# A change to a kernel

A Trainium2 kernel in raw Bass. Each change is traced through the code before it is run; then its result is given, and at the end why.

## The inputs

From the reference program:

~~~python
kernel_name = 'mk_sandwich_d2_jaxref_r8_2efd0b'
~~~

The reference program's inputs, by name, type and shape:

~~~text
L0_attn_x: float32 [8, 256, 128]
L0_attn_Wq: float32 [128, 128]
L0_attn_bq: float32 [128]
L0_attn_Wk: float32 [128, 128]
L0_attn_bk: float32 [128]
L0_attn_Wv: float32 [128, 128]
L0_attn_bv: float32 [128]
L0_attn_Wo: float32 [128, 128]
L0_attn_bo: float32 [128]
L0_attn_J_attn: float32 [16, 8, 8]
L0_attn_lambda_attn: float32 []
L0_ffn_wg: float32 [64, 128]
L0_ffn_shared_w1: float32 [768, 128]
L0_ffn_shared_w2: float32 [128, 384]
L0_ffn_expert_w1: float32 [64, 768, 128]
L0_ffn_expert_w2: float32 [64, 128, 384]
L1_attn_ln_g: float32 [128]
L1_attn_ln_b: float32 [128]
L1_attn_sq_w: float32 [128, 128]
L1_attn_sq_b: float32 [128]
L1_attn_srw_w: float32 [128, 128]
L1_attn_srw_b: float32 [128]
L1_attn_res_scale: float32 [1]
L1_attn_in_proj_w: float32 [128, 512]
L1_attn_conv_w: float32 [256, 4]
L1_attn_conv_b: float32 [256]
L1_attn_x_proj_w: float32 [256, 40]
L1_attn_dt_w: float32 [8, 256]
L1_attn_dt_b: float32 [256]
L1_attn_A_log: float32 [256, 16]
L1_attn_D: float32 [256]
L1_attn_out_proj_w: float32 [256, 128]
L1_ffn_router_w: float32 [128, 8]
L1_ffn_up_w: float32 [7, 128, 512]
L1_ffn_gate_w: float32 [7, 128, 512]
L1_ffn_down_w: float32 [7, 512, 128]
L1_ffn_shared_up_w: float32 [128, 512]
L1_ffn_shared_gate_w: float32 [128, 512]
L1_ffn_shared_down_w: float32 [512, 128]
~~~

## The kernel

This version passes the check below. Parts that the changes do not touch are left out, as marked.

~~~python
from contextlib import ExitStack, contextmanager
import concourse.bass as bass
from concourse import mybir
F32 = mybir.dt.float32
BF16 = mybir.dt.bfloat16
I32 = mybir.dt.int32
ALU = mybir.AluOpType
ACT = mybir.ActivationFunctionType
AX = mybir.AxisListType
P = 128
NB, S, E = 8, 256, 128
TOK = NB * S
NT = TOK // P
TPB = S // P
CH = 512
NCH = TOK // CH
TPC = CH // P
# ... lines 18 to 21 left out
    def sem(name):
        taken.append(nc.alloc_semaphore(prefix + name))
        return taken[-1]
# ... lines 25 to 27 left out
class Steps:
    def __init__(self, eng, sem, passes=None):
        self.eng, self.sem, self.n, self.passes = eng, sem, 0, passes
    def __call__(self, ins):
        ins.then_inc(self.sem, 1)
        self.n = self.n + 1
        return ins
    def wait(self):
        self.eng.wait_ge(self.sem, self.n)
        if self.passes is not None and not isinstance(self.n, int):
            self.eng.sem_inc(self.passes, 1)
    def then(self, ins):
        self(ins)
        self.wait()
def per_row(ap, n):
    return ap.unsqueeze(2).to_broadcast([ap.shape[0], ap.shape[1], n])
class Norms:
    def __init__(self, sb, sem, n):
# ... lines 46 to 48 left out
        self.half = sb("ln_half", [P, TPC])
        self.stats_ready, self.rstd_ready = sem("ln_stats_ready"), sem("ln_rstd_ready")
        self.half_ready = sem("ln_half_ready")
    def statistics(self, dve, step, k, c, src):
        tiles = range(c * TPC, (c + 1) * TPC)
        for t in tiles:
            step(dve.bn_stats(self.moments[:, k, t, :], src[:, t, :]))
        step.wait()
        for t in tiles:
            a = dve.bn_aggr(self.mean_var[:, k, t, :], self.moments[:, k, t, :])
        a.then_inc(self.stats_ready, 1)
    def apply(self, dve, k, c, src, dst):
        dve.wait_ge(self.rstd_ready, k * NCH + c + 1)
        for t in range(c * TPC, (c + 1) * TPC):
            a = dve.tensor_scalar(dst[:, t, :], src[:, t, :], self.mean_var[:, k, t, 0:1], self.rstd[:, k, t:t + 1],
                                  ALU.subtract, ALU.mult)
        return a
    def rows(self, dve, step, k, src, dst, done):
        for c in range(NCH):
            self.statistics(dve, step, k, c, src)
        for c in range(NCH):
            self.apply(dve, k, c, src, dst).then_inc(done, 1)
    def residual(self, dve, step, k, c, src, X, done):
        step.then(self.apply(dve, k, c, src, src))
        at = slice(c * TPC, (c + 1) * TPC)
        dve.tensor_tensor(X[:, at], X[:, at], src[:, at], ALU.add).then_inc(done, 1)
    def prepare(self, pool):
        pool.memset(self.half[:], -0.5).then_inc(self.half_ready, 1)
    def roots(self, pool, step, k):
        pool.wait_ge(self.half_ready, 1)
        for c in range(NCH):
            at = slice(c * TPC, (c + 1) * TPC)
# ... lines 81 to 83 left out
            pool.tensor_tensor(self.rstd[:, k, at], self.var_eps[:, k, at], self.half[:], ALU.pow
                               ).then_inc(self.rstd_ready, 1)
H, D = 16, 8
PARTS = 3
BLOCKS = 6
FEAT = 2 * D
# ... lines 90 to 93 left out
HU = H // 2
RING = HU
UNITS = 2 * NB
SLOTS = 6
AHEAD = 4
def attention(nc, io, X, ident, results):
    with ExitStack() as ctx:
        def sb(name, shape, dt=F32):
            return ctx.enter_context(nc.sbuf_tensor(name, shape, dt))
        def psum(name, shape, dt=F32):
            return ctx.enter_context(nc.psum_tensor(name, shape, dt))
        sem = ctx.enter_context(semaphores(nc, "a_"))
        w = sb("a_w", [P, 5, E])
        vec = sb("a_vec", [P, 4])
        rowb = sb("a_rowb", [P, 2, E])
        Hn = sb("a_hn", [P, NT, E])
        Y = sb("a_y", [P, NT, E])
        hT = sb("a_hT", [P, TOK])
        TQ = sb("a_tq", [P, TOK])
        S4 = sb("a_s4", [P, 4, TOK])
        V = sb("a_v", [P, NT, H, D + 1])
        part = sb("a_part", [P, AHEAD, 2 * PARTS, 2, S], BF16)
        rest = sb("a_rest", [P, 2, 2, 2, S])
        QS = [sb(f"a_qs{i}", [KALL, HU, S], BF16) for i in range(SLOTS)]
        KS = [sb(f"a_ks{i}", [KALL, HU, S], BF16) for i in range(SLOTS)]
        mx = sb("a_mx", [P, 2, TPB, HU])
        mr = sb("a_mr", [P, TPB, HU])
# ... lines 121 to 123 left out
        identB = sb("a_identB", [P, P], BF16)
        PT = sb("a_pt", [P, RING, TPB, S])
        Vb = sb("a_vb", [P, 2, TPB, H, 32])
        OU = sb("a_ou", [P, 2, 2, S])
        rden = sb("a_rden", [P, 2, 2, TPB, 4])
        O = sb("a_o", [P, TPB, E])
        OT = sb("a_ot", [P, S])
        zero = sb("a_zero", [P, ZW])
        ps1 = [psum(f"a_s1_{i}", [P, TPB, S]) for i in range(2)]
        ps2 = [psum(f"a_s2_{i}", [P, TPB, S]) for i in range(2)]
        pso = [psum(f"a_po{i}", [P, 2, S]) for i in range(2)]
        pst = psum("a_pt_", [P, 2, TPB, P])
# ... lines 136 to 149 stand in the diff
        v_psum, v_ready, v_ones = sem("v_psum"), sem("v_ready"), sem("v_ones")
        first_split, split_ready = sem("first_split"), sem("split_ready")
        stack_ready = [sem(f"stack{i}") for i in range(SLOTS)]
        vb_ready = sem("vb_ready")
        rows_psum, rows_maxed = sem("rows_psum"), sem("rows_maxed")
        k_ready, max_rows = sem("k_ready"), sem("max_rows")
        parts_ready, maxT_psum, maxT_ready = sem("parts_ready"), sem("maxT_psum"), sem("maxT_ready")
        cols_psum, exp_ready, pv_done = sem("cols_psum"), sem("exp_ready"), sem("pv_done")
        ou_ready, ot_psum = sem("ou_ready"), sem("ot_psum")
# ... lines 159 to 161 left out
        dve_step, act_step, pool_step = sem("dve_step"), sem("act_step"), sem("pool_step")
        NLOAD = 12
        block = ctx.enter_context(nc.Block())
        def piece(b, c):
            return part[:, b % AHEAD, c:2 * PARTS - c:2 * PARTS - 1 - 2 * c]
        def split_first(eng, step, b):
            src = S4[:, :, b * S:(b + 1) * S].rearrange("p (k a) t -> p k a t", k=2)
            step.then(eng.tensor_copy(piece(b, 0), src))
            step.then(eng.tensor_tensor(rest[:, b % 2], src, piece(b, 0), ALU.subtract))
        def split_rest(eng, step, b):
            step.then(eng.tensor_copy(piece(b, 1), rest[:, b % 2]))
# ... lines 173 to 188 stand in the diff
            def bounce_out(b):
                if b == 0:
                    sp.wait_ge(first_split, 1)
                else:
                    sp.wait_ge(split_ready, b)
                sp.dma_start(bounce[b:b + 1].rearrange("b c f t -> f (b c) t"),
                             part[:, b % AHEAD].rearrange("p c a t -> p (c a) t")).then_inc(bounced[b % AHEAD], 16)
            def stack(u):
                q, (b, hh) = u % SLOTS, divmod(u, 2)
                if u >= SLOTS:
                    sp.wait_ge(cols_psum, (u - SLOTS + 1) * HU)
                sp.wait_ge(bounced[b % AHEAD], 16 * (b // AHEAD + 1))
                src = bounced_rows[b, :, hh]
                at = 0
                for n in (3 * FEAT, 2 * FEAT, FEAT):
                    for dst, rows in ((QS, slice(0, n)), (KS, slice(KROWS - n, KROWS))):
                        sp.dma_start(dst[q][at:at + n].rearrange("r h t -> r (h t)"), src[rows]
# ... lines 206 to 217 left out
                    bounce_out(b + 1)
                stack(2 * b)
                stack(2 * b + 1)
            for n in range(per_batch * NB):
                sp.dma_start(cleared_rows[n:n + 1].rearrange("n p x -> (n p) x"), zero[:]).then_inc(cleared, 16)
            sp.wait_ge(cleared, 16 * per_batch * NB)
        @block.gpsimd
        def _(pool):
            step = Steps(pool, pool_step)
# ... lines 227 to 235 stand in the diff
                pool.tensor_copy(Vb[:, b % 2, :, :, 0:D + 1], V[:, b * TPB:(b + 1) * TPB]).then_inc(vb_ready, 1)
                pool.wait_ge(vb_ready, b + 1)
            def selects(q):
                pool.tensor_copy(KS[q][KROWS:KALL], per_row(selF[KROWS:KALL], S)).then_inc(k_ready, 1)
                pool.wait_ge(k_ready, q + 1)
            def spread_max(u):
                pool.wait_ge(maxT_ready, u + 1)
                if u >= SLOTS:
                    pool.wait_ge(cols_psum, (u - SLOTS + 1) * HU)
# ... lines 245 to 274 stand in the diff
                if b + 1 < NB:
                    spread_max(2 * b + 2)
                if more:
                    split_rest(pool, step, b + AHEAD).then_inc(split_ready, 1)
                    pool.wait_ge(split_ready, b + AHEAD)
# ... lines 280 to 306 stand in the diff
            def transposed(b):
                act.wait_ge(oT_psum, b + 1)
                act.activation(OT[:], psm[:, 0:S], ACT.Copy).then_inc(oT_ready, 1)
            def copy_max(u, hh):
                act.wait_ge(maxT_psum, u + 1)
                if u > 1:
                    act.wait_ge(max_rows, u - 1)
                act.activation(mT[hh][KROWS:KALL], psm[0:MROWS, 0:S], ACT.Copy).then_inc(maxT_ready, 1)
            def one(b):
                for hh in range(2):
                    u = 2 * b + hh
                    first = u == 0
                    for h in range(HU):
# ... lines 320 to 322 left out
                        act.activation(PT[:, h], ps2[h % 2][:], ACT.Exp).then_inc(exp_ready, 1)
# ... lines 324 to 326 left out
                            evacuate(u - 1, 1 - hh)
                        if h == 7 and hh == 0 and b:
                            transposed(b - 1)
            step.wait()
            copy_max(0, 0)
            for b in range(NB):
                one(b)
            evacuate(UNITS - 1, 1)
            transposed(NB - 1)
# ... lines 336 to 343 stand in the diff
                dve.wait_ge(v_psum, c + 1)
                dve.tensor_tensor(V[:, c * TPC:(c + 1) * TPC, :, 0:D],
                                  ps1[c % 2][:].rearrange("p a (t h d) -> p (a t) h d", h=H, d=D),
                                  rowb[:, 0, :].rearrange("p (h d) -> p h d", d=D).unsqueeze(1)
                                  .to_broadcast([P, TPC, H, D]), ALU.add).then_inc(v_ready, 1)
                if c == 0:
                    dve.wait_ge(qj_ready, 1)
                    split_first(dve, step, 0)
                    split_rest(dve, step, 0).then_inc(first_split, 1)
            def maxima(u, hh, h):
                dve.wait_ge(rows_psum, u * HU + h + 1)
                dve.tensor_reduce(mx[:, hh, :, h], ps1[h % 2][:], AX.X, ALU.max, negate=True).then_inc(rows_maxed, 1)
            def split_max(u, hh):
                dve.wait_ge(rows_maxed, (u + 1) * HU)
# ... lines 358 to 366 stand in the diff
                src = pst[:].rearrange("p g t (h c) -> p g t h c", c=32)
                dve.reciprocal(rden[:, hh], src[:, :, :, :, D]).then_inc(den_ready, 1)
                dve.wait_ge(den_ready, u + 1)
                for g in range(2):
                    m = dve.tensor_tensor(
                        O[:].rearrange("p t (g h d) -> p g t h d", g=4, d=D)[:, 2 * hh + g],
                        src[:, g, :, :, 0:D], rden[:, hh, g].unsqueeze(3).to_broadcast([P, TPB, 4, D]), ALU.mult)
                m.then_inc(o_ready, 1)
            def project(b):
                dve.wait_ge(y_psum, b + 1)
                dve.tensor_tensor(Y[:, b * TPB:(b + 1) * TPB],
                                  psm[:, S:2 * S].rearrange("p (t e) -> p t e", e=E),
                                  rowb[:, 1:2, :].to_broadcast([P, TPB, E]), ALU.add).then_inc(y_ready, 1)
# ... lines 380 to 399 left out
            for c in range(NCH - 1):
                norms.statistics(dve, step, 1, c, Y)
            normalise(UNITS - 1, 1)
            norms.residual(dve, step, 1, 0, Y, X, x_done)
            norms.residual(dve, step, 1, 1, Y, X, x_done)
            project(NB - 1)
            norms.residual(dve, step, 1, 2, Y, X, x_done)
            dve.wait_ge(y_ready, NB)
            norms.statistics(dve, step, 1, NCH - 1, Y)
            norms.residual(dve, step, 1, NCH - 1, Y, X, x_done)
# ... lines 410 to 423 stand in the diff
                    pe.matmul((qbank, kbank)[n][c % 2], w[:, n, :], hT[:, at],
# ... lines 425 to 434 stand in the diff
                pe.matmul(psm[:], w[:, 4, :], TQ[:, at], start=True, stop=True).then_inc(qj_psum, 1)
            def by_rows(u, h):
                q = u % SLOTS
                if h == 0:
                    pe.wait_ge(stack_ready[q], 16 * 6 * (u // SLOTS + 1))
                if u or h > 1:
                    pe.wait_ge(rows_maxed, u * HU + h - 1)
                for it in range(TPB):
                    m = pe.matmul(ps1[h % 2][:, it], QS[q][0:KROWS, h, it * P:(it + 1) * P],
                                  KS[q][0:KROWS, h, :], start=True, stop=True)
                m.then_inc(rows_psum, 1)
            def by_columns(u, h):
                q = u % SLOTS
                if u or h > 1:
# ... lines 449 to 454 stand in the diff
                m.then_inc(cols_psum, 1)
            def pv(u, hh, s, g):
                pe.wait_ge(exp_ready, u * HU + 4 * g + 4)
                if g == 0 and u > 1:
                    pe.wait_ge(ou_ready, u - 1)
                for jt in range(TPB):
                    for k in range(4):
                        m = pe.matmul(pso[hh][32 * k:32 * k + 32, g, :], Vb[:, s, jt, HU * hh + 4 * g + k, :],
                                      PT[:, 4 * g + k, jt, :], start=(jt == 0), stop=(jt == TPB - 1))
                m.then_inc(pv_done, 1)
            def max_transposed(u, hh):
                pe.wait_ge(parts_ready, u + 1)
                for it in range(TPB):
                    m = pe.matmul(psm[0:MROWS, it * P:(it + 1) * P], mp[hh][:, it].rearrange("p c h -> p (c h)"),
                                  identB[:], start=True, stop=True)
                m.then_inc(maxT_psum, 1)
            def to_rows(u, hh):
# ... lines 472 to 474 left out
                for g in range(2):
                    for it in range(TPB):
                        m = pe.transpose(pst[:, g, it, :], OU[:, hh, g, it * P:(it + 1) * P], ident[:])
                m.then_inc(ot_psum, 1)
            def o_transposed(b):
                pe.wait_ge(o_ready, 2 * b + 2)
                for it in range(TPB):
                    m = pe.transpose(psm[:, it * P:(it + 1) * P], O[:, it, :], ident[:])
# ... lines 483 to 486 left out
                    m = pe.matmul(psm[:, S + it * P:S + (it + 1) * P], OT[:, it * P:(it + 1) * P], w[:, 3, :],
                                  start=True, stop=True)
                m.then_inc(y_psum, 1)
            pe.wait_ge(v_ready, NCH)
            pe.wait_ge(qj_ready, NCH)
            pe.wait_ge(qk_ready, 2 * NCH)
            for h in range(HU):
                by_rows(0, h)
# ... lines 495 to 501 stand in the diff
                    u = 2 * b + hh
                    pe.wait_ge(vb_ready, b + 1)
                    for h in range(HU):
                        by_columns(u, h)
                        if u + 2 < UNITS:
                            by_rows(u + 2, h)
                        if h == 1 and u + 1 < UNITS:
                            if hh == 0 and b > 1:
# ... lines 510 to 540 left out
ROWW = E + NE
# ... lines 542 to 549 left out
def route(nc, io, X, ident, rows, slots, tab, ST, W1, W2):
    with ExitStack() as ctx:
        def sb(name, shape, dt=F32):
            return ctx.enter_context(nc.sbuf_tensor("r_" + name, shape, dt))
        def psum(name, shape, dt=F32):
            return ctx.enter_context(nc.psum_tensor("r_" + name, shape, dt))
        sem = ctx.enter_context(semaphores(nc, "r_"))
        Hn = sb("hn", [P, NT, E])
        hT = sb("hT", [P, TOK])
# ... lines 559 to 574 left out
        flat_slots = sb("flat", [NSLOT // P, P])
# ... lines 576 to 582 left out
        loaded, prefetched = sem("loaded"), sem("prefetched")
        norms, normed = Norms(sb, sem, 1), sem("normed")
        hT_psum, hT_ready = sem("hT_psum"), sem("hT_ready")
# ... lines 586 to 597 left out
        def _(sp):
            for dst, src in ((wg, "wgT"), (w1, "sw1T")):
                sp.dma_start(dst[:], io[src]).then_inc(loaded, 16)
# ... lines 601 to 603 left out
            out = rows.rearrange("(t p) c -> p t c", p=P)
            sp.wait_ge(normed, NCH)
            sp.dma_start(out[:, :, 0:E], Hn[:]).then_inc(rows_out, 16)
# ... lines 607 to 616 left out
        def _(pool):
            step = Steps(pool, pool_step)
# ... lines 619 to 634 left out
        def _(act):
            for c in range(NCH):
                act.wait_ge(hT_psum, c + 1)
                act.activation(hT[:, c * CH:(c + 1) * CH], pt[c % 2][:], ACT.Copy).then_inc(hT_ready, 1)
            act.wait_ge(centred, 1)
            act.activation(R[:], G[:], ACT.Exp).then_inc(exp_ready, 1)
            for c in range(NCH):
                for j in range(FT):
# ... lines 643 to 647 left out
                    act.activation(linear[:, n % 2], pairs[n % 2][1][:], ACT.Copy).then_inc(silu_ready, 1)
                act.wait_ge(down_psum, c + 1)
                act.activation(ST[:, c * CH:(c + 1) * CH], pd[:], ACT.Copy).then_inc(down_read, 1)
        @block.vector
        def _(dve):
            v = dve
            step = Steps(dve, dve_step)
            norms.rows(dve, step, 0, X, Hn, normed)
# ... lines 656 to 673 left out
            flat = "p t e -> p (t e)"
            step.then(v.tensor_tensor_scan(C[:].rearrange(flat), one[:].to_broadcast([P, NT * NE]),
                                           M[:].rearrange(flat), 0.0, ALU.mult, ALU.add))
# ... lines 677 to 680 left out
            step.then(v.tensor_copy(keyT[:], pl[:].rearrange(flat)))
# ... lines 682 to 700 left out
            def join(n, early, dst):
                rows_ = slice(0, n)
# ... lines 703 to 710 left out
                for b in range(CAP_BITS):
                    at = slice(SHIFT - 2 ** b, SHIFT - 2 ** b + CAP)
# ... lines 713 to 721 left out
            step.then(v.tensor_scalar(dest[:], keys, -1.0, float(NZ), ALU.mult, ALU.add))
            step(v.tensor_copy(tab[:, :, 1, :], dest[:]))
            step.wait()
            step.then(v.tensor_scalar(dest[:], dest[:], float(NZ - 1), None, ALU.min))
# ... lines 726 to 728 left out
        def _(pe):
            pe.wait_ge(loaded, 16 * 3)
            for c in range(NCH):
                pe.wait_ge(normed, c + 1)
                if c >= 2:
                    pe.wait_ge(hT_ready, c - 1)
                for j in range(TPC):
                    t = pe.transpose(pt[c % 2][:, j * P:(j + 1) * P], Hn[:, c * TPC + j, :], ident[:])
                t.then_inc(hT_psum, 1)
            pe.wait_ge(hT_ready, NCH)
            for t in range(NT):
                m = pe.matmul(pl[:, t, :], hT[:, t * P:(t + 1) * P], wg[:], start=True, stop=True)
            m.then_inc(logits_psum, 1)
            for c in range(NCH):
                at = slice(c * CH, (c + 1) * CH)
                for j in range(FT):
# ... lines 745 to 747 left out
                    pe.matmul(pairs[n % 2][0][:], w1[:, FF + j * P:FF + (j + 1) * P], hT[:, at],
                              start=True, stop=True)
                    pe.matmul(pairs[n % 2][1][:], w1[:, j * P:(j + 1) * P], hT[:, at],
                              start=True, stop=True).then_inc(up_psum, 1)
                if c == 1:
                    pe.wait_ge(key_ready, 1)
                    flat = pl[:].rearrange("p t e -> p (t e)")
                    for j in range(NT // 2):
                        m = pe.transpose(flat[:, j * P:(j + 1) * P], key[:, j].rearrange("p h e -> p (h e)"), ident[:])
# ... lines 757 to 765 left out
            pe.transpose(pd[:, 0:NSLOT // P], flat_slots[:], ident[0:NSLOT // P, 0:NSLOT // P]).then_inc(slots_psum, 1)
def experts(nc, io, ident, rows, results, tab, W1, W2):
    with ExitStack() as ctx:
        def sb(name, shape, dt=F32):
            return ctx.enter_context(nc.sbuf_tensor("e_" + name, shape, dt))
        def psum(name, shape, dt=F32):
            return ctx.enter_context(nc.psum_tensor("e_" + name, shape, dt))
        sem = ctx.enter_context(semaphores(nc, "e_"))
# ... lines 774 to 786 left out
        loaded = [sem("loaded0"), sem("loaded1")]
# ... lines 788 to 806 left out
        def _(pool):
            def gather(g):
# ... lines 809 to 812 left out
                for c in range(GC):
                    pool.indirect_dma_start(G[s][:, c, :], None, rows,
# ... lines 815 to 834 left out
        def _(act):
            def turned(g, s):
                act.wait_ge(in_psum, g + 1)
                act.activation(GT[s % 2][:], pt[:, 0:GC].rearrange("p c r -> p (c r)"), ACT.Copy).then_inc(in_ready, 1)
# ... lines 839 to 844 left out
            def downs(g, j, first):
# ... lines 846 to 848 left out
                act.activation(D_[:, 2 * j * CAP:(2 * j + 2) * CAP], pd[j][:].rearrange("p e c -> p (e c)"),
                               ACT.Copy).then_inc(down_ready, 1)
            turned(0, 0)
            silus(0, 0, True)
            def one(g, s, k):
                first, last = g == 0, g == NG - 1
                for e in range(GE):
                    if not (last and e == 3):
                        silus(g if e < 3 else g + 1, (e + 1) % GE, first and e < 3)
                    if e == 2 and not last:
                        turned(g + 1, s + 1)
# ... lines 860 to 898 left out
        def _(pe):
            def turn(g, s, k):
                pe.wait_ge(gathered[s], 16 * GC * (k + 1))
                for c in range(GC):
                    m = pe.transpose(pt[:, c, :], G[s][:, c, 0:E], ident[:])
                m.then_inc(in_psum, 1)
            def up(g, s, k, e, first):
# ... lines 906 to 912 left out
                at = slice(e * CAP, (e + 1) * CAP)
# ... lines 914 to 929 left out
            def turn_out(g):
                pe.wait_ge(down_ready, 2 * g + 2)
                for c in range(GC):
                    m = pe.transpose(pt[:, c, :], D_[:, c * P:(c + 1) * P], ident[:])
                m.then_inc(out_psum, 1)
            turn(0, 0, 0)
            up(0, 0, 0, 0, True)
            def one(g, s, k):
                first, last = g == 0, g == NG - 1
                after = (s + 1) % SLOTS_G, k + (s + 1) // SLOTS_G
                for e in range(GE):
# ... lines 941 to 945 left out
                    if e == 2 and not last:
                        if not first:
                            pe.wait_ge(out_ready, g)
                        turn(g + 1, *after)
# ... lines 950 to 955 left out
def combine(nc, io, X, ident, results, ST):
    with ExitStack() as ctx:
        def sb(name, shape, dt=F32):
            return ctx.enter_context(nc.sbuf_tensor("c_" + name, shape, dt))
        sem = ctx.enter_context(semaphores(nc, "c_"))
        norms = Norms(sb, sem, 1)
# ... lines 962 to 964 left out
        ps = [ctx.enter_context(nc.psum_tensor(f"c_ps{i}", [P, TPC, E], F32)) for i in range(NCH)]
        loaded = [sem(f"loaded{t}") for t in range(NT)]
        summed, sums_read, x_done = sem("summed"), sem("sums_read"), sem("x_done")
# ... lines 968 to 975 left out
        def _(pe):
            for c in range(NCH):
                for j in range(TPC):
                    t = c * TPC + j
                    if t % 2 == 0:
                        pe.wait_ge(loaded[t], 16)
                        for k in range(TOPK):
                            pe.matmul(ps[c][:, j, :], ident[:], Z[:, t, k, :], start=(k == 0), stop=False)
                    m = pe.matmul(ps[c][:, j, :], ST[:, t * P:(t + 1) * P], ident[:], start=(t % 2 == 1), stop=True)
                m.then_inc(summed, 1)
        @block.gpsimd
        def _(pool):
            step = Steps(pool, pool_step)
# ... lines 989 to 991 left out
        def _(act):
            for c in range(NCH):
                act.wait_ge(summed, c + 1)
                act.activation(Y[:, c * TPC:(c + 1) * TPC], ps[c][:], ACT.Copy).then_inc(sums_read, 1)
        @block.vector
        def _(dve):
            step = Steps(dve, dve_step)
            def residual(c):
                norms.residual(dve, step, 0, c, Y, X, x_done)
            for c in range(NCH):
                for t in range(c * TPC + 1, (c + 1) * TPC, 2):
# ... lines 1003 to 1006 left out
                tiles = Y[:, c * TPC:(c + 1) * TPC].rearrange("p (t two) e -> p t two e", two=2)
                step.then(dve.tensor_tensor(tiles[:, :, 1], tiles[:, :, 1],
                                            odd[:, c * TPC // 2:(c + 1) * TPC // 2], ALU.add))
                norms.statistics(dve, step, 0, c, Y)
# ... lines 1011 to 1023 left out
def mamba(nc, io, X, ident, brows):
    with ExitStack() as ctx:
        def sb(name, shape, dt=F32):
            return ctx.enter_context(nc.sbuf_tensor("m_" + name, shape, dt))
        def psum(name, shape, dt=F32):
            return ctx.enter_context(nc.psum_tensor("m_" + name, shape, dt))
        sem = ctx.enter_context(semaphores(nc, "m_"))
# ... lines 1031 to 1038 left out
        vec = sb("vec", [P, 16])
# ... lines 1040 to 1060 left out
        vecs = {"g": 0, "b": 1, "sq_b": 2, "srw_b": 3, "scale": 4, "conv_b": 6, "dt_b": 8, "D": 10}
        def col(name, i=0):
            return vec[:, vecs[name] + i:vecs[name] + i + 1]
        loaded, vec_loaded, factor_ready = sem("loaded"), sem("vec_loaded"), sem("factor_ready")
        norms, n2_ready, x_done = Norms(sb, sem, 2), sem("n2_ready"), sem("x_done")
# ... lines 1066 to 1085 left out
        dve_step, pool_step, act_step = sem("dve_step"), sem("pool_step"), sem("act_step")
        block = ctx.enter_context(nc.Block())
        NLOAD, NVEC = 9, 11
# ... lines 1089 to 1111 left out
        def _(sp):
            for dst, src in ((sq, "sq_w"), (srw, "srw_w"), (win, "in_proj_w"), (wdt, "dt_w")):
                sp.dma_start(dst[:], io[src]).then_inc(loaded, 16)
# ... lines 1115 to 1117 left out
            sp.dma_start(wconv[:], io["conv_wT"][:, 0:P].unsqueeze(0).to_broadcast([P, DC, P])).then_inc(loaded, 16)
            sp.dma_start(taps[:], io["conv_w"][P:DI]).then_inc(loaded, 16)
            sp.wait_ge(loaded, 16 * NLOAD)
# ... lines 1121 to 1123 left out
            def spread_b(p):
# ... lines 1125 to 1128 left out
                sp.dma_start(Bs[p % BRING][:], brows[g * BG:(g + 1) * BG, c * CH:(c + 1) * CH].unsqueeze(0)
                             .to_broadcast([P, BG, CH])).then_inc(b_loaded[p % BRING], 16)
            def spread_c(p):
# ... lines 1132 to 1134 left out
                sp.dma_start(Cs[p % 2][:], brows[last:last + 1, c * CH:(c + 1) * CH].to_broadcast([P, CH])
# ... lines 1136 to 1148 left out
        def _(pool):
            step = Steps(pool, pool_step)
# ... lines 1151 to 1153 left out
            for c in range(NCH):
                at = slice(c * TPC, (c + 1) * TPC)
# ... lines 1156 to 1161 left out
            for h in range(DH):
                pool.tensor_scalar(diagD[:, h], ident[:], col("D", h), 1.0, ALU.mult, ALU.mult).then_inc(diag_ready, 1)
            pool.wait_ge(expA_ready, 1)
            pool.tensor_scalar(negA[:], expA[:], -1.0, 1.0, ALU.mult, ALU.mult).then_inc(negA_ready, 1)
            def delta_u(c):
                pool.wait_ge(delta_ready, c + 1)
                at = slice(c * CH, (c + 1) * CH)
                pool.tensor_tensor(du[:, :, at], delta[:, :, at], U[:, :, at], ALU.mult).then_inc(du_ready, 1)
            delta_u(0)
            def read_out(m):
# ... lines 1172 to 1175 left out
                row = Cs[m // SHARE % 2][:].unsqueeze(1).to_broadcast([P, DH, CH])
                pool.tensor_tensor(hC[m % HRING][:], hst[m % SRING][:], row, ALU.mult).then_inc(pool_hC_ready, 1)
            for m, c, n in units():
# ... lines 1179 to 1186 left out
                row = Bs[m // BG % BRING][:, m % BG, :].unsqueeze(1).to_broadcast([P, DH, CH])
# ... lines 1188 to 1194 left out
        def _(act):
            step = Steps(act, act_step)
            for n in ("g", "b", "sq_b", "srw_b"):
                act.dma_start(col(n), io["m_" + n].unsqueeze(1)).then_inc(vec_loaded, 16)
            act.dma_start(col("scale"), io["res_scale"].unsqueeze(1).to_broadcast([P, 1])).then_inc(vec_loaded, 16)
            for n in ("conv_b", "dt_b", "D"):
                for h in range(DH):
                    act.dma_start(col(n, h), io["m_" + n][h * P:(h + 1) * P].unsqueeze(1)).then_inc(vec_loaded, 16)
            act.wait_ge(loaded, 16 * NLOAD)
            act.wait_ge(vec_loaded, 16 * NVEC)
            for c in range(NCH):
                act.wait_ge(hT_psum, c + 1)
                act.activation(gT[:, c], bank[c % 2], ACT.Identity, bias=col("b"), scale=col("g")
                               ).then_inc(gT_ready, 1)
            def u(c):
                at = slice(c * CH, (c + 1) * CH)
                act.wait_ge(u_psum, DH * c + 1)
                act.activation(U[:, 0, at], bank[4 + 2 * (c % 2)], ACT.Silu, bias=col("conv_b", 0)
# ... lines 1213 to 1215 left out
            def dt(c):
                act.wait_ge(dbc_psum, c + 1)
                act.activation(Brow[:, c * CH:(c + 1) * CH], bank[0][0:2 * DS, :], ACT.Copy).then_inc(rows_ready, 1)
                act.activation(dtT[:, c * CH:(c + 1) * CH], bank[0][BCR:BCR + DR, :], ACT.Copy
                               ).then_inc(dt_ready, 1)
            def dl(c):
                at = slice(c * CH, (c + 1) * CH)
                for h in range(DH):
                    act.wait_ge(dl_psum, DH * c + h + 1)
                    act.activation(du[:, h, at], bank[2 + h], ACT.Abs, bias=col("dt_b", h)).then_inc(dl_read, 1)
            over_chunks(u, dt, dl)
            act.wait_ge(dl_read, DH * NCH)
            for c in range(NCH):
                at = slice(c * CH, (c + 1) * CH)
                act.activation(du[:, :, at], du[:, :, at], ACT.Exp, scale=-1.0).then_inc(e_ready, 1)
            act.activation(expA[:], alog[:], ACT.Exp).then_inc(expA_ready, 1)
            for c in range(NCH):
                act.wait_ge(e_ready, c + 1)
                act.activation(logs[c], du[:, :, c * CH:(c + 1) * CH], ACT.Ln, bias=1.0
# ... lines 1235 to 1240 left out
            for c in range(NCH // 2):
                at = slice(c * CH, (c + 1) * CH)
                act.activation(SZ[:, :, at], SZ[:, :, at], ACT.Silu).then_inc(z_ready, DH)
            act.wait_ge(negA_ready, 1)
            for m, c, n in units():
# ... lines 1246 to 1252 left out
                for h in range(DH):
                    x = act.activation(dA[s][:, h, :, 1:S],
                                       delta[:, h, c * CH:(c + 1) * CH].rearrange("p (b t) -> p b t", t=S)[:, :, 1:S],
                                       ACT.Exp, scale=negA[:, h, n:n + 1])
                x.then_inc(dA_ready, 1)
            for c in range(NCH):
                act.wait_ge(out_psum, c + 1)
                act.activation(gT[:, c], bank[c], ACT.Copy).then_inc(out_ready, 1)
        @block.vector
        def _(dve):
            v = dve
            step = Steps(dve, dve_step)
            for c in range(NCH):
                norms.statistics(dve, step, 0, c, X)
            for c in range(NCH):
                dve.wait_ge(factor_ready, c + 1)
                for t in range(c * TPC, (c + 1) * TPC):
# ... lines 1270 to 1272 left out
            dve.wait_ge(loaded, 16 * NLOAD)
            dve.wait_ge(vec_loaded, 16 * NVEC)
            v.tensor_tensor(wconv[:], wconv[:], win[:, 0:P].unsqueeze(1).to_broadcast([P, DC, P]), ALU.mult
# ... lines 1276 to 1307 left out
            norms.apply(dve, 0, 0, X, N1).then_inc(n1_late, 1)
            convolve(1)
            norms.apply(dve, 0, 1, X, N1).then_inc(n1_late, 1)
# ... lines 1311 to 1316 left out
            norms.apply(dve, 0, 2, X, N1).then_inc(n1_late, 1)
            norms.apply(dve, 0, 3, X, N1).then_inc(n1_late, 1)
# ... lines 1319 to 1323 left out
            def lose(c):
                at = slice(c * CH, (c + 1) * CH)
# ... lines 1326 to 1328 left out
            def soften(c):
                at = slice(c * CH, (c + 1) * CH)
# ... lines 1331 to 1354 left out
            def read_out(m):
# ... lines 1356 to 1360 left out
                v.tensor_tensor(hC[m % HRING][:], hst[m % SRING][:], pC[j % 2][:].unsqueeze(1).to_broadcast([P, DH, CH]),
                                ALU.mult).then_inc(hC_ready, 1)
            def gated(c):
                dve.wait_ge(hC_used, DS * (c + 1))
                dve.wait_ge(z_ready, DH * NCH)
                for h in range(DH):
                    at = slice(c * CH, (c + 1) * CH)
# ... lines 1368 to 1382 left out
            for c in range(NCH):
                if c + 1 < NCH:
                    gate(c + 1)
                at = slice(c * TPC, (c + 1) * TPC)
                dve.wait_ge(tok_psum, c + 1)
                dve.wait_ge(n1_late, c + 1)
                v.scalar_tensor_tensor(N2[:, at], bank[c].rearrange("p (t e) -> p t e", e=E), col("scale"), N1[:, at],
                                       ALU.mult, ALU.add).then_inc(tok_read, 1)
                dve.wait_ge(tok_read, c + 1)
                norms.statistics(dve, step, 1, c, N2)
                if c:
                    norms.residual(dve, step, 1, c - 1, N2, X, x_done)
            norms.residual(dve, step, 1, NCH - 1, N2, X, x_done)
        @block.tensor
        def _(pe):
            pe.wait_ge(loaded, 16 * NLOAD)
            def turn(c):
                pe.wait_ge(n2_ready, c + 1)
                if c > 1:
                    pe.wait_ge(gT_ready, c - 1)
                for j in range(TPC):
                    m = pe.transpose(bank[c % 2][:, j * P:(j + 1) * P], N2[:, c * TPC + j, :], ident[:])
                m.then_inc(hT_psum, 1)
            turn(0)
            for c in range(NCH):
                if c + 1 < NCH:
                    turn(c + 1)
# ... lines 1410 to 1476 left out
            def broadcast(m, c, n):
# ... lines 1478 to 1480 left out
                pe.matmul(pC[j % 2][:], ident[0:BCR, DS + n:DS + n + 1].to_broadcast([BCR, P]),
                          Brow[:, c * CH:(c + 1) * CH],
                          start=True, stop=True).then_inc(c_psum, 1)
            def add(m, c, n):
# ... lines 1485 to 1490 left out
                for h in range(DH):
                    x = pe.matmul(acc[h][:], ident[:], hC[m % HRING][:, h, :], start=False, stop=(n == DS - 1))
# ... lines 1493 to 1525 left out
TILES = (TOK + NR * (P - 1)) // P
NROW = TILES * P
ALPHA = 2.0
XG, YS, WS = 4, 3, 8
WROW = 2 * RH + RT * E
def switch(nc, io, X, ident, xs, ys, out):
    with ExitStack() as ctx:
        def sb(name, shape, dt=F32):
            return ctx.enter_context(nc.sbuf_tensor("s_" + name, shape, dt))
        def psum(name, shape, dt=F32):
            return ctx.enter_context(nc.psum_tensor("s_" + name, shape, dt))
        sem = ctx.enter_context(semaphores(nc, "s_"))
        R4, Y = sb("r4", [P, NT, XW]), sb("y", [P, NT, E])
        Hn = R4[:, :, 0:E]
        hT = sb("hT", [P, TOK])
# ... lines 1541 to 1572 left out
        px, py = px_[:, 0:P], [b[:, 0:E] for b in py_]
        front = [px_, py_[0]]
        w_in = [sem(f"w_in{i}") for i in range(WS)]
        loaded, cleared, zero_ready = sem("loaded"), sem("cleared"), sem("zero_ready")
        norms, normed = Norms(sb, sem, 2), sem("normed")
        hT_psum, hT_ready = sem("hT_psum"), sem("hT_ready")
# ... lines 1579 to 1585 left out
        x_in = [sem(f"x_in{i}") for i in range(-(-TILES // XG))]
# ... lines 1587 to 1599 left out
        def _(sp):
# ... lines 1601 to 1606 left out
            sp.dma_start(ys.rearrange("(p q r) c -> p q (r c)", p=P, r=2),
                         none[:].unsqueeze(1).to_broadcast([P, NT // 2, 2 * E])).then_inc(blank, 16)
            src = xs.rearrange("(t p) c -> p t c", p=P)
# ... lines 1610 to 1619 left out
            for j in range(0, TILES, XG):
                at = slice(j, min(j + XG, TILES))
                sp.dma_start(xt[:, at], src[:, at]).then_inc(x_in[j // XG], 16)
# ... lines 1623 to 1629 left out
            by_tile = out.rearrange("b (t p) e -> p (b t) e", p=P)
            for c in range(NCH):
                sp.wait_ge(final_ready, c + 1)
                sp.dma_start(by_tile[:, chunk(c)], X[:, chunk(c)]).then_inc(out_done, 16)
# ... lines 1634 to 1672 left out
        def _(act):
            for c in range(NCH):
                act.wait_ge(hT_psum, c + 1)
                act.activation(hT[:, c * CH:(c + 1) * CH], front[c % 2][:], ACT.Copy).then_inc(hT_ready, 1)
# ... lines 1677 to 1697 left out
            def turned(j):
# ... lines 1699 to 1701 left out
                act.activation(xT[j % 2][:], px, ACT.Copy).then_inc(xT_ready, 1)
# ... lines 1703 to 1716 left out
            for c in range(NCH):
                act.wait_ge(shift_ready, c + 1)
                for t in range(c * TPC, (c + 1) * TPC):
                    a = act.activation(Y[:, t, :], Y[:, t, :], ACT.Identity, bias=shift[:, t:t + 1],
                                       scale=norms.rstd[:, 1, t:t + 1])
                a.then_inc(scaled, 1)
        @block.vector
        def _(dve):
# ... lines 1725 to 1746 left out
            flat = "p e t -> p (e t)"
# ... lines 1748 to 1784 left out
            def result(j):
                dve.wait_ge(y_psum, j + 1)
                dve.wait_ge(x_in[j // XG], 16)
# ... lines 1788 to 1814 left out
        def _(pe):
            pe.wait_ge(loaded, 16 * 3)
            for c in range(NCH + 1):
                if c < NCH:
                    pe.wait_ge(normed, c + 1)
                    if c >= 2:
                        pe.wait_ge(hT_ready, c - 1)
# ... lines 1822 to 1824 left out
                if c:
                    pe.wait_ge(hT_ready, c)
# ... lines 1827 to 1864 left out
            def turn(j):
                pe.wait_ge(x_in[j // XG], 16)
                if j:
                    pe.wait_ge(xT_ready, j)
                pe.transpose(px, xt[:, j, 0:E], ident[:]).then_inc(xT_psum, 1)
# ... lines 1870 to 1905 left out
def sandwich(nc, io, out):
    rows = nc.dram_tensor("expert_rows", (TOK, ROWW), F32, kind="Internal").ap()
    results = nc.dram_tensor("pick_results", (NZ, E), F32, kind="Internal").ap()
    slots = nc.dram_tensor("expert_slots", (NSLOT,), F32, kind="Internal").ap()
    xs = nc.dram_tensor("sorted_rows", (NROW, XW), F32, kind="Internal").ap()
    ys = nc.dram_tensor("token_results", (TOK, E), F32, kind="Internal").ap()
    brows = nc.dram_tensor("state_inputs", (2 * DS, TOK), F32, kind="Internal").ap()
    with ExitStack() as ctx:
        X = ctx.enter_context(nc.sbuf_tensor("X", [P, NT, E], F32))
        ident = ctx.enter_context(nc.sbuf_tensor("identity", [P, P], F32))
# ... lines 1916 to 1926 left out
def kernel(**inputs):
# ... lines 1928 to 1941 left out
    Jd = np.zeros((E, E), np.float32)
# ... lines 1943 to 1949 left out
    arrays = dict(
        x=attn("x"), ident=np.eye(P, dtype=np.float32), sel=sel,
        WqT=by_feature(attn("Wq").T), WkT=by_feature(attn("Wk").T), WvT=attn("Wv").T, WoT=attn("Wo").T, Jd=Jd,
        bq=by_feature(attn("bq")), bk=by_feature(attn("bk")), bv=attn("bv"), bo=attn("bo"),
        lam=attn("lambda_attn").reshape(1),
# ... lines 1955 to 1967 left out
    io, fed = {}, {}
    for name, array in arrays.items():
        fed[f"in_{name}_dram"] = np.ascontiguousarray(array)
        io[name] = nc.dram_tensor(f"in_{name}_dram", array.shape, mybir.dt.from_np(array.dtype),
                                  kind="ExternalInput").ap()
# ... lines 1973 to 1976 left out
~~~

## The check

Each version is built for the chip and then run in the instruction-level simulator with its race detector on. The run must end, and the outputs must be finite and agree with the reference within bounds. A version can fail by a data race, a semaphore race, a deadlock, NaN or inf, wrong values, a read of memory that it has not written, or a refusal by the build. The simulator fills memory that was never written with NaN and refuses most reads of bytes that still belong to an earlier tile.

## Change 1, to the kernel above

~~~diff
--- before.py
+++ after.py
@@ -136,14 +136,15 @@
         psm = psum("a_pm", [P, CH])
         def flat(bank):
             return bank[:].rearrange("p a b -> p (a b)")
-        wide = [flat(x) for x in (ps1[0], ps1[1], ps2[0], ps2[1])]
+        pst_flat = pst[:].rearrange("p a b c -> p (a b c)")
+        turned = [pst_flat, flat(ps1[1]), pst_flat, pst_flat]
         qbank, kbank = [flat(x) for x in ps2], [flat(x) for x in pso]
         bounce = nc.dram_tensor("a_bounce", (NB, PARTS * 4, P, S), BF16, kind="Internal").ap()
         bounced_rows = bounce.rearrange("b (c a) (d u h) t -> b (c a d) u (h t)", a=2, u=2, h=HU)
         loaded, bounced = sem("loaded"), [sem(f"bounced{i}") for i in range(AHEAD)]
         norms = Norms(lambda name, shape: sb("a_" + name, shape), sem, 2)
         zero_ready, cleared = sem("zero_ready"), sem("cleared")
-        x_ready, x_done = sem("x_ready"), sem("x_done")
+        x_in, x_done = [sem(f"x_in{c}") for c in range(NCH)], sem("x_done")
         normed, hT_psum, hT_ready = sem("normed"), sem("hT_psum"), sem("hT_ready")
         qk_psum, qk_ready = sem("qk_psum"), sem("qk_ready")
         qj_psum, qj_ready = sem("qj_psum"), sem("qj_ready")
@@ -173,16 +174,16 @@
             return eng.tensor_tensor(piece(b, 2), rest[:, b % 2], piece(b, 1), ALU.subtract)
         @block.sync
         def _(sp):
-            sp.dma_start(X[:], io["x"].rearrange("b (t p) e -> p (b t) e", p=P)).then_inc(x_ready, 16)
-            for n, name in enumerate(("WqT", "WkT", "WvT", "WoT", "Jd")):
-                sp.dma_start(w[:, n, :], io[name]).then_inc(loaded, 16)
-            for n, name in enumerate(("bq", "bk")):
-                sp.dma_start(vec[:, n:n + 1], io[name].unsqueeze(1)).then_inc(loaded, 16)
-            sp.dma_start(vec[:, 2:3], io["lam"].unsqueeze(1).to_broadcast([P, 1])).then_inc(loaded, 16)
+            by_tile = io["x"].rearrange("b (t p) e -> p (b t) e", p=P)
+            for c in range(NCH):
+                at = slice(c * TPC, (c + 1) * TPC)
+                sp.dma_start(X[:, at], by_tile[:, at]).then_inc(x_in[c], 16)
+                if c == 0:
+                    sp.dma_start(ident[:], io["ident"]).then_inc(loaded, 16)
             for n, name in enumerate(("bv", "bo")):
                 sp.dma_start(rowb[:, n, :], io[name].unsqueeze(0).to_broadcast([P, E])).then_inc(loaded, 16)
-            sp.dma_start(ident[:], io["ident"]).then_inc(loaded, 16)
             sp.dma_start(selF[KROWS:KALL], io["sel"]).then_inc(loaded, 16)
+            sp.dma_start(vec[:, 2:3], io["lam"].unsqueeze(1).to_broadcast([P, 1])).then_inc(loaded, 16)
             sp.wait_ge(zero_ready, 1)
             cleared_rows = results.rearrange("(n p r) e -> n p (r e)", p=P, r=ZW // E)
             per_batch = cleared_rows.shape[0] // NB
@@ -227,9 +228,8 @@
             pool.memset(zero[:], 0.0).then_inc(zero_ready, 1)
             norms.prepare(pool)
             pool.memset(V[:, :, :, D:D + 1], 1.0).then_inc(v_ones, 1)
+            step.then(pool.memset(Vb[:], 0.0))
             norms.roots(pool, step, 0)
-            pool.wait_ge(norms.rstd_ready, NCH)
-            step.then(pool.memset(Vb[:], 0.0))
             def v_of(b):
                 if b > 1:
                     pool.wait_ge(pv_done, 4 * (b - 1))
@@ -245,30 +245,36 @@
                 pool.tensor_copy(QS[u % SLOTS][KROWS:KALL],
                                  mT[u % 2][KROWS:KALL].unsqueeze(1).to_broadcast([MROWS, HU, S])).then_inc(max_rows, 1)
                 pool.wait_ge(max_rows, u + 1)
+            pool.wait_ge(loaded, 16 * NLOAD)
+            pool.wait_ge(norms.rstd_ready, NCH)
+            for q in range(3):
+                selects(q)
             pool.wait_ge(qj_ready, 1)
+            pool.wait_ge(first_split, 1)
             split_first(pool, step, 1)
             split_rest(pool, step, 1).then_inc(split_ready, 1)
             pool.wait_ge(split_ready, 1)
-            pool.wait_ge(loaded, 16 * NLOAD)
-            selects(0)
-            selects(1)
             pool.wait_ge(v_ready, 1)
             for b in range(2):
                 v_of(b)
             pool.wait_ge(qj_ready, NCH)
             pool.wait_ge(v_ready, NCH)
-            for b in range(2, AHEAD):
-                split_first(pool, step, b)
-                split_rest(pool, step, b).then_inc(split_ready, 1)
-                pool.wait_ge(split_ready, b)
+            split_first(pool, step, 2)
+            split_rest(pool, step, 2).then_inc(split_ready, 1)
+            pool.wait_ge(split_ready, 2)
             spread_max(0)
-            for q in range(2, SLOTS):
-                selects(q)
+            split_first(pool, step, 3)
+            split_rest(pool, step, 3).then_inc(split_ready, 1)
+            pool.wait_ge(split_ready, 3)
+            selects(3)
             for b in range(NB):
                 more = b + AHEAD < NB
                 if b > 1:
                     v_of(b)
                 spread_max(2 * b + 1)
+                if b == 0:
+                    selects(4)
+                    selects(5)
                 if more:
                     pool.wait_ge(bounced[b % AHEAD], 16 * (b // AHEAD + 1))
                     split_first(pool, step, b + AHEAD)
@@ -280,27 +286,36 @@
             norms.roots(pool, step, 1)
         @block.scalar
         def _(act):
-            for c in range(NCH):
+            for n, name in enumerate(("WqT", "WkT", "WvT")):
+                act.dma_start(w[:, n, :], io[name]).then_inc(loaded, 16)
+            for n, name in enumerate(("bq", "bk")):
+                act.dma_start(vec[:, n:n + 1], io[name].unsqueeze(1)).then_inc(loaded, 16)
+            act.dma_start(w[:, 4, :], io["Jd"]).then_inc(loaded, 16)
+            act.dma_start(w[:, 3, :], io["WoT"]).then_inc(loaded, 16)
+            step = Steps(act, act_step)
+            def turned_in(c):
                 act.wait_ge(hT_psum, c + 1)
-                act.activation(hT[:, c * CH:(c + 1) * CH], wide[c], ACT.Copy).then_inc(hT_ready, 1)
+                act.activation(hT[:, c * CH:(c + 1) * CH], turned[c], ACT.Copy).then_inc(hT_ready, 1)
+            turned_in(0)
+            turned_in(1)
             act.wait_ge(loaded, 16 * NLOAD)
-            step = Steps(act, act_step)
-            step(act.activation(identB[:], ident[:], ACT.Copy))
             for c in range(NCH):
                 at = slice(c * CH, (c + 1) * CH)
-                for n in range(2):
-                    act.wait_ge(qk_psum, 2 * c + n + 1)
-                    src = (qbank, kbank)[n][c % 2]
-                    if n == 0:
-                        step.then(act.activation(S4[:, 0, at], src, ACT.Identity, bias=vec[:, 0:1]))
-                        act.activation(TQ[:, at], S4[:, 0, at], ACT.Tanh).then_inc(qk_ready, 1)
-                        act.wait_ge(qk_ready, 2 * c + 1)
-                        step(act.activation(S4[:, 0, at], S4[:, 0, at], ACT.Copy, scale=float(D) ** -0.5))
-                    else:
-                        step(act.activation(S4[:, 2, at], src, ACT.Identity, bias=vec[:, 1:2]))
-                        act.activation(S4[:, 3, at], src, ACT.Tanh, bias=vec[:, 1:2]).then_inc(qk_ready, 1)
+                act.wait_ge(qk_psum, 2 * c + 1)
+                src = qbank[c % 2]
+                step.then(act.activation(S4[:, 0, at], src, ACT.Identity, bias=vec[:, 0:1]))
+                act.activation(TQ[:, at], S4[:, 0, at], ACT.Tanh).then_inc(qk_ready, 1)
+                act.wait_ge(qk_ready, 2 * c + 1)
+                step(act.activation(S4[:, 0, at], S4[:, 0, at], ACT.Copy, scale=float(D) ** -0.5))
+                act.wait_ge(qk_psum, 2 * c + 2)
+                src = kbank[c % 2]
+                step(act.activation(S4[:, 2, at], src, ACT.Identity, bias=vec[:, 1:2]))
+                act.activation(S4[:, 3, at], src, ACT.Tanh, bias=vec[:, 1:2]).then_inc(qk_ready, 1)
+                if c + 2 < NCH:
+                    turned_in(c + 2)
                 act.wait_ge(qj_psum, c + 1)
                 act.activation(S4[:, 1, at], psm[:], ACT.Copy, scale=vec[:, 2:3]).then_inc(qj_ready, 1)
+            step(act.activation(identB[:], ident[:], ACT.Copy))
             def evacuate(u, hh):
                 act.wait_ge(pv_done, 2 * u + 2)
                 act.activation(OU[:, hh], pso[hh][:], ACT.Copy).then_inc(ou_ready, 1)
@@ -336,8 +351,19 @@
         @block.vector
         def _(dve):
             step = Steps(dve, dve_step)
-            dve.wait_ge(x_ready, 16)
-            norms.rows(dve, step, 0, X, Hn, normed)
+            def measured(c):
+                dve.wait_ge(x_in[c], 16)
+                norms.statistics(dve, step, 0, c, X)
+            def applied(c):
+                norms.apply(dve, 0, c, X, Hn).then_inc(normed, 1)
+            measured(0)
+            measured(1)
+            applied(0)
+            measured(2)
+            applied(1)
+            measured(3)
+            applied(2)
+            applied(3)
             dve.wait_ge(loaded, 16 * NLOAD)
             dve.wait_ge(v_ones, 1)
             for c in range(NCH):
@@ -358,9 +384,9 @@
                 if u > 1:
                     dve.wait_ge(maxT_psum, u - 1)
                 src, part_ = mx[:, hh], mp[hh]
-                step.then(dve.tensor_copy(part_[:, :, 0], src))
+                step.then(dve.tensor_tensor(part_[:, :, 0], src, src, ALU.max))
                 step.then(dve.tensor_tensor(mr[:], src, part_[:, :, 0], ALU.subtract))
-                step.then(dve.tensor_copy(part_[:, :, 1], mr[:]))
+                step.then(dve.tensor_tensor(part_[:, :, 1], mr[:], mr[:], ALU.max))
                 dve.tensor_tensor(part_[:, :, 2], mr[:], part_[:, :, 1], ALU.subtract).then_inc(parts_ready, 1)
             def normalise(u, hh):
                 dve.wait_ge(ot_psum, u + 1)
@@ -410,14 +436,18 @@
         @block.tensor
         def _(pe):
             pe.wait_ge(loaded, 16 * NLOAD)
-            for c in range(NCH):
+            def turn(c):
                 pe.wait_ge(normed, c + 1)
+                if c > 1:
+                    pe.wait_ge(hT_ready, (c, c - 1)[c == 2])
                 for j in range(TPC):
-                    t = pe.transpose(wide[c][:, j * P:(j + 1) * P], Hn[:, c * TPC + j, :], ident[:])
+                    t = pe.transpose(turned[c][:, j * P:(j + 1) * P], Hn[:, c * TPC + j, :], ident[:])
                 t.then_inc(hT_psum, 1)
+            turn(0)
+            turn(1)
             for c in range(NCH):
                 at = slice(c * CH, (c + 1) * CH)
-                pe.wait_ge(hT_ready, NCH if c == 0 else c + 1)
+                pe.wait_ge(hT_ready, c + 1)
                 if c >= 2:
                     pe.wait_ge(qk_ready, 2 * (c - 1))
                 for n in range(2):
@@ -425,10 +455,14 @@
                               start=True, stop=True).then_inc(qk_psum, 1)
                 if c >= 2:
                     pe.wait_ge(v_ready, c - 1)
+                if c == 1:
+                    pe.wait_ge(hT_ready, 2)
                 for j in range(TPC):
                     v = pe.matmul(ps1[c % 2][:].rearrange("p a b -> p (a b)")[:, j * P:(j + 1) * P],
                                   hT[:, (c * TPC + j) * P:(c * TPC + j + 1) * P], w[:, 2, :], start=True, stop=True)
                 v.then_inc(v_psum, 1)
+                if c + 2 < NCH:
+                    turn(c + 2)
                 pe.wait_ge(qk_ready, 2 * c + 1)
                 if c >= 1:
                     pe.wait_ge(qj_ready, c)
@@ -449,6 +483,7 @@
                     pe.wait_ge(exp_ready, u * HU + h - 1)
                 if h == 0:
                     pe.wait_ge(max_rows, u + 1)
+                    pe.wait_ge(k_ready, min(u + 1, SLOTS))
                 for jt in range(TPB):
                     m = pe.matmul(ps2[h % 2][:, jt], KS[q][:, h, jt * P:(jt + 1) * P], QS[q][:, h, :],
                                   start=True, stop=True)
@@ -495,7 +530,6 @@
             max_transposed(0, 0)
             for h in range(HU):
                 by_rows(1, h)
-            pe.wait_ge(k_ready, SLOTS)
             def one(b):
                 s = b % 2
                 for hh in range(2):
~~~

### Trace

1. The diff, in order.
- PSUM names: `wide` becomes `turned = [pst_flat, flat(ps1[1]), pst_flat, pst_flat]`. `x_ready` becomes four `x_in[c]`.
- SP: X is loaded by chunk. ident, bv, bo, sel and lam stay on SP under `loaded`.
- Pool: the `Vb` memset moves before `norms.roots`. The `selects` calls are spread out, a `first_split` wait is added, and `spread_max(0)` moves ahead of the split of batch 3.
- ACT: seven weight and vector DMAs are added, `turned_in(c)` is interleaved with the QK evacuation, and the `identB` copy moves from before the chunk loop to after it.
- DVE: statistics and apply are interleaved. `split_max` uses max(src, src) in place of two copies.
- PE: `turn(c)` is interleaved, `by_columns` waits on `k_ready` per slot, and the single `k_ready` wait is removed.

2. Load count. SP issues ident, bv, bo, sel, lam, which is 5. ACT issues WqT, WkT, WvT, bq, bk, Jd, WoT, which is 7. The sum is 12 = `NLOAD`, and every reader waits for the full 192. Each `x_in[c]` has one DMA of 16, and `measured(c)` waits for 16. Closed.

3. `turned` banks. `pst` holds 2*2*128 = 512 fp32, one bank. Does `turn(2)` overwrite chunk 0 before ACT reads it? `(c, c - 1)[c == 2]` gives 1 for c = 2, so `hT_ready >= 1`, meaning `turned_in(0)` is done. For c = 3 it gives 3, so `turned_in(2)` is done. The V matmul of c = 1 writes `ps1[1]` after `hT_ready >= 2`. The V matmul of c = 0 writes `ps1[0]`, which nothing else holds. PE waits `hT_ready >= 4` at c = 3, which also protects the later use of `pst`. Closed.

4. PE against ACT in the chunk loop, looking for a cycle. PE c = 0: q0, k0, V0, turn(2), then `qk_ready >= 1`, then qj. ACT c = 0: q, k, `turned_in(2)` (hT_psum 3, signalled by turn(2) before PE's qk wait), then qj_psum 1. PE c = 1: `hT_ready >= 2`, q1, k1, V1, turn(3) with `hT_ready >= 3`, which ACT c = 0 gives without needing anything of PE c = 1. ACT c = 1 then takes hT_psum 4 and qj_psum 2. PE c = 2 needs `qk_ready >= 2` and `v_ready >= 1`; DVE reaches V0 after all four `applied`. PE c = 3 needs `hT_ready >= 4` and `qk_ready >= 4`, both from ACT c = 1. No cycle.

5. DVE norms. `applied(0)` waits `rstd_ready >= 1`, which Pool raises from chunk 0 statistics. `measured(1)` is already issued, and `applied(3)` waits for 4. Does apply read an unfinished `mean_var`? Pool's increment follows `stats_ready` of that chunk, which rides on the last `bn_aggr`, so the read is ordered. Closed. The `Vb` memset uses `step.then`, so it completes before roots begin and long before `v_of`.

6. Pool order. `selects(0..2)` need selF, covered by `loaded`. The `first_split` wait is met by DVE after v_psum 1 and qj_ready 1, neither of which needs Pool beyond the norms. `spread_max(0)` needs `maxT_ready >= 1`: this goes through PE `by_rows(0)`, which needs stack 0, which SP issues after `bounce_out(1)` at most in the printed order (`bounce_out(b + 1)` then `stack(2 * b)`), so `split_ready >= 1` suffices. Batch 3 is first needed by `bounce_out(3)` before stack(4), for `by_rows(4)` at u = 2. Pool finishes it before its loop, after `spread_max(0)`, which does not wait on it. Closed.

7. `k_ready`. `by_columns(u, 0)` waits `min(u + 1, 6)`: u = 0 needs 1, u = 3 needs 4, u = 4 needs 5, u = 5 and later need 6. Increments come in order q = 0..5, each waited on by Pool. `selects(4)` and `selects(5)` follow `spread_max(1)`, which needs unit 1's maxima but not the u = 4 columns. `by_rows` reads only rows 0:KROWS, so an unwritten selector row is not read there. Closed.

8. `split_max`: `tensor_tensor` with max of a value with itself gives that value rounded to the output dtype, just as the copy did. Both inputs are the same SBUF tensor, so their quadrants agree. The stepped waits remain. Closed.

9. `identB`. The writer is now `step(act.activation(identB[:], ident[:], ACT.Copy))` after the chunk loop, hence after the fourth `qj_ready` increment. The reader is PE in `max_transposed`: `pe.matmul(psm..., mp[hh]..., identB[:])`, first called as `max_transposed(0, 0)`. What orders the two? Before the change the copy preceded the QK activations on ACT's strict FIFO, and PE's `pe.wait_ge(qj_ready, NCH)` came later on the same ACT stream. Now `qj_ready = 4` is raised by an instruction issued before the copy, so it says nothing about it. `qk_ready` 8 and `hT_ready` 4 are earlier still.

10. Other paths to the reader. The copy increments only `act_step`, and `step.wait()` puts the wait on ACT itself. The next ACT signal is `maxT_ready` from `copy_max(0, 0)`, which waits on `maxT_psum >= 1`, raised by the very matmul that reads `identB`. So that signal comes after the read. `max_transposed` waits on `parts_ready >= 1`, from DVE, whose chain is `rows_maxed`, `rows_psum`, `by_rows(0)`, `stack_ready[0]`, `bounced[0]`, `first_split`. `first_split` follows `qj_ready >= 1` only. In the printed lines none of these links takes an ACT event after qj chunk 3. The stretch from `pe.wait_ge(v_ready, NCH)` through `by_rows(0, h)` to `max_transposed(0, 0)` is contiguous and has no other wait. The middle of SP's program and the DVE unit loop are partly left out; no printed line there waits on `act_step`.

11. How does it show? The Trainium skill states that engines run in parallel and are ordered only through semaphores. The bounce through DRAM and eight row products take long, so the copy will almost surely have landed with right values, and neither NaN nor a wrong number is likely. The fault is an unordered ACT write and PE read of the same SBUF bytes.

12. Weighing. The bank reuse, load counts, Pool order and `k_ready` all close. The `identB` move leaves its first cross-engine read with no semaphore path on any schedule, since `act_step` is seen only by ACT. The race detector is expected to report it as a data race. The remaining doubt is an unseen wait or a detector that judges by elapsed time.

Verdict before the run: it fails with a data race (chance of passing: 12 in 100).

### Result

The version failed with a data race.

~~~text
RaceCondition: Single-core race (core 0)
READ(a_identB) without proper synchronization with prior op WRITE(a_identB) which is Activation instruction #36, but this READ is only synchronized with Activation instructions through #35.
Prior Instruction I-479 : ACT Activation out=[dt.bfloat16@a_identB_set:[[128, 128], [1, 128]]] in=[dt.float32@identity_set:[[128, 128], [1, 128]], 0, 1, 0] func=ActivationFunctionType.Copy  update:S[a_act_step]++1
Current Instruction I-1687 :  PE Matmult wait:S[a_parts_ready]>=1 out=[dt.float32@a_pm_set:[[512, 24], [1, 128]]] in=[dt.bfloat16@a_identB_set:[[128, 128], [1, 128]], dt.bfloat16@a_mp0_set:[[48, 128], [1, 24]]] start_tensor_calc=True stop_tensor_calc=True tile_size=(128, 32) tile_position=(0, 0) 
~~~

## Trying a fix

Steps 9 and 10 found this fault: I-479, Activation #36, writes `a_identB`, while PE's matmul I-1687 is ordered only through #35, the fourth `qj_ready` signaller. The repair must put the copy before that signaller, which PE already awaits; no new wait is needed.

~~~diff
--- before.py
+++ after.py
@@ -314,7 +314,8 @@
                 if c + 2 < NCH:
                     turned_in(c + 2)
+                if c == NCH - 1:
+                    step(act.activation(identB[:], ident[:], ACT.Copy))
                 act.wait_ge(qj_psum, c + 1)
                 act.activation(S4[:, 1, at], psm[:], ACT.Copy, scale=vec[:, 2:3]).then_inc(qj_ready, 1)
-            step(act.activation(identB[:], ident[:], ACT.Copy))
             def evacuate(u, hh):
                 act.wait_ge(pv_done, 2 * u + 2)
~~~

The copy now precedes the last `qj_ready` increment on ACT, and PE waits for `qj_ready >= NCH` before `max_transposed(0, 0)`. `ident` is already covered by the `loaded` wait. The copy still adds one to `act_step`, before the same final `step.wait()`, and waits for nothing new, so no count or cycle changes. The remaining risk is a second race, hidden so far, in the changed Pool order or bank reuse; the printed waits there appear closed. Chance of passing: 88 in 100.

The patched version passed the check.

The run confirms that the race is gone and that it hid no second fault the check reports; the patched version was not run on a chip. The patch cures the fault and gives up only the copy's place after the last `qj` activation. "The repair must put the copy before that signaller" is too strong: a PE wait for `act_step` at 13 before `max_transposed(0, 0)` would also order it.

## Why change 1 failed

The deciding rule is in the Trainium skill: engines run in parallel and only semaphores order them. Before the change the copy stood ahead of the chunk loop; the first `step.then` waited for it on ACT, and the last `qj_ready` increment came later, so PE's wait covered it. A chip lacks that order too in the failing version, though the eight row products and DVE's work on their maxima, which stand between PE's wait for the last `qj_ready` and the read, likely hide the hazard in time (not run).

The trace in hindsight. The forecast was right. Steps 9 and 10 decided it, by the real cause. Step 10 is false in "`first_split` follows `qj_ready >= 1` only": DVE also waits there on `v_psum` 1, `v_ones` and `loaded`. None of these brings ACT past the chunk 3 `qj` activation, so the finding stands. Step 10 also rested on left-out SP and DVE lines; the message settles that no unseen wait covers the copy. Step 11's view that the values would likely come out right is a guess and not run. Its appeal to the bounce is weak: the first bounce waits only for `first_split`, which follows the first `qj_ready` increment, so it may be over before the copy is issued. The patched version passed with the bank reuse, Pool order and `k_ready` changes of steps 3 to 7 and the `split_max` change of step 8 in place, which bears them out for the simulator.

To carry over. When an instruction is moved later on its engine, check that every cross-engine reader still waits on at least one signal that is raised only once that instruction has completed. An own-engine step semaphore tells another engine nothing unless that engine waits on it or on something raised later.
